# Second-layer normalisation moments gathered per block during the pass, with the block schedules of passes 0 and 2 moved and new Vector-engine ordering waits

A Trainium2 kernel in raw Bass, reviewed for correctness before it was run.

## The reference

~~~python
import numpy as np
import jax
import jax.numpy as jnp
def _softmax(x, axis=-1):
    return jax.nn.softmax(x, axis=axis)
def _gelu(x):
    return jax.nn.gelu(x, approximate=True)
def _silu(x):
    return jax.nn.silu(x)
def _sigmoid(x):
    return jax.nn.sigmoid(x)
def _layernorm(x, axis=-1, eps=1e-05):
    m = jnp.mean(x, axis=axis, keepdims=True)
    v = jnp.var(x, axis=axis, keepdims=True)
    return (x - m) / jnp.sqrt(v + eps)
def _scatter_add(tgt, idx, src, axis=0):
    return tgt.at[idx].add(src)
def _segment_sum(src, seg, n):
    return jax.ops.segment_sum(src, seg, n)
kernel_name = 'mk_gnn_resnorm_d4_gnn_r8_f2c5f4'
def setup_inputs(seed: int=0):
    np.random.seed(seed)
    _w = jnp.asarray
    def _rec_inputs():
        import jax
        import jax.numpy as jnp
        _gk = jax.random.key(seed)
        x = -0.000202 + 1 * jax.random.normal(jax.random.fold_in(_gk, 1), (12500, 64), jnp.float32)
        src = jax.random.randint(jax.random.fold_in(_gk, 2), (200000,), 0, 12500, jnp.int32)
        dst = jax.random.randint(jax.random.fold_in(_gk, 3), (200000,), 0, 12500, jnp.int32)
        _o = jnp.argsort(dst, stable=True)
        src = src[_o]
        dst = dst[_o]
        edge_attr_64 = -5.16925e-05 + 1.00005 * jax.random.normal(jax.random.fold_in(_gk, 11), (200000, 64), jnp.float32)
        edge_type_8 = jax.random.randint(jax.random.fold_in(_gk, 13), (200000,), 0, 8, jnp.int32)
        edge_weight = jax.random.uniform(jax.random.fold_in(_gk, 14), (200000,), jnp.float32, 0.0, 0.999999)
        return (x, src, dst, edge_attr_64, edge_type_8, edge_weight)
    x, src, dst, edge_attr_64, edge_type_8, edge_weight = _rec_inputs()
    def _L0_gnn_setup():
        import jax, jax.numpy as jnp
        import numpy as np
        N = 12500
        E = 200000
        D_IN = 64
        D_OUT = 64
        key = jax.random.key(seed)
        k1, k2, k3, k4, k5 = jax.random.split(key, 5)
        x = jax.random.normal(k1, (N, D_IN), dtype=jnp.float32)
        edge_index = jax.random.randint(k2, (2, E), 0, N, dtype=jnp.int32)
        edge_weight = jax.random.uniform(k3, (E,), dtype=jnp.float32)
        gain = float(np.sqrt(2.0))
        limit = gain * float(np.sqrt(6.0 / (D_IN + D_OUT)))
        W_self = jax.random.uniform(k4, (D_OUT, D_IN), minval=-limit, maxval=limit, dtype=jnp.float32)
        W_neigh = jax.random.uniform(k5, (D_OUT, D_IN), minval=-limit, maxval=limit, dtype=jnp.float32)
        bias = jnp.zeros((D_OUT,), dtype=jnp.float32)
        return {'x': x, 'edge_index': edge_index, 'edge_weight': edge_weight, 'W_self': W_self, 'W_neigh': W_neigh, 'bias': bias}
    _L0_gnn_all = _L0_gnn_setup()
    _L0_gnn_in = {k: v for k, v in _L0_gnn_all.items() if k in ('W_self', 'W_neigh', 'bias')}
    del _L0_gnn_all
    def _L1_gnn_setup():
        import jax, jax.numpy as jnp
        import numpy as np
        N_NODES = 12500
        N_EDGES = 200000
        D = 64
        key = jax.random.key(seed)
        ks = jax.random.split(key, 7)
        x = jax.random.normal(ks[0], (N_NODES, D), dtype=jnp.float32)
        edge_index = jax.random.randint(ks[1], (2, N_EDGES), 0, N_NODES, dtype=jnp.int64)
        edge_attr = jax.random.normal(ks[2], (N_EDGES, D), dtype=jnp.float32)
        s = 1.0 / np.sqrt(D)
        W1 = jax.random.normal(ks[3], (D, D), dtype=jnp.float32) * s
        b1 = jnp.zeros((D,), dtype=jnp.float32)
        W2 = jax.random.normal(ks[4], (D, D), dtype=jnp.float32) * s
        b2 = jnp.zeros((D,), dtype=jnp.float32)
        return {'x': x, 'edge_index': edge_index, 'edge_attr': edge_attr, 'W1': W1, 'b1': b1, 'W2': W2, 'b2': b2}
    _L1_gnn_all = _L1_gnn_setup()
    _L1_gnn_in = {k: v for k, v in _L1_gnn_all.items() if k in ('W1', 'b1', 'W2', 'b2')}
    del _L1_gnn_all
    def _L2_gnn_setup():
        import jax, jax.numpy as jnp
        import numpy as np
        N_NODES = 12500
        N_EDGES = 200000
        IN_F = 64
        OUT_F = 64
        BN_EPS = 1e-05
        LRELU_SLOPE = 0.01
        key = jax.random.key(seed)
        k1, k2, k3, k4 = jax.random.split(key, 4)
        node_features = jax.random.normal(k1, (N_NODES, IN_F), dtype=jnp.float32)
        edge_index = jax.random.randint(k2, (2, N_EDGES), 0, N_NODES, dtype=jnp.int64)
        W = jax.random.normal(k3, (OUT_F, 2 * IN_F), dtype=jnp.float32) * 0.08
        b = jax.random.normal(k4, (OUT_F,), dtype=jnp.float32) * 0.01
        gamma = jnp.ones((OUT_F,), dtype=jnp.float32)
        beta = jnp.zeros((OUT_F,), dtype=jnp.float32)
        return {'node_features': node_features, 'edge_index': edge_index, 'W': W, 'b': b, 'gamma': gamma, 'beta': beta}
    _L2_gnn_all = _L2_gnn_setup()
    _L2_gnn_in = {k: v for k, v in _L2_gnn_all.items() if k in ('W', 'b', 'gamma', 'beta')}
    del _L2_gnn_all
    def _L3_gnn_setup():
        import jax, jax.numpy as jnp
        import numpy as np
        NEG_SLOPE = 0.2
        def _gat_relation(x, src, dst, mask, N, Wr, a_src, a_dst, br):
            h = x @ Wr
            s = h @ a_src
            d = h @ a_dst
            e = jax.nn.leaky_relu(s[src] + d[dst], negative_slope=NEG_SLOPE)
            e = jnp.where(mask, e, -jnp.inf)
            m = jax.ops.segment_max(e, dst, num_segments=N)
            w = jnp.where(mask, jnp.exp(e - m[dst]), 0.0)
            denom = jax.ops.segment_sum(w, dst, num_segments=N)
            alpha = w / denom[dst]
            msg = alpha[:, None] * h[src]
            return jax.ops.segment_sum(msg, dst, num_segments=N) + br
        key = jax.random.key(seed)
        ks = jax.random.split(key, 9)
        N, E, D, F, R = (12500, 200000, 64, 64, 8)
        x = jax.random.normal(ks[0], (N, D), dtype=jnp.float32)
        edge_index = jax.random.randint(ks[1], (2, E), 0, N, dtype=jnp.int32)
        edge_type = jax.random.randint(ks[2], (E,), 0, R, dtype=jnp.int32)
        W_self = jax.random.normal(ks[3], (D, F), dtype=jnp.float32) * 0.1
        b_self = jax.random.normal(ks[4], (F,), dtype=jnp.float32) * 0.1
        W = jax.random.normal(ks[5], (R, D, F), dtype=jnp.float32) * 0.1
        att_src = jax.random.normal(ks[6], (R, F), dtype=jnp.float32) * 0.1
        att_dst = jax.random.normal(ks[7], (R, F), dtype=jnp.float32) * 0.1
        bias = jax.random.normal(ks[8], (R, F), dtype=jnp.float32) * 0.1
        return {'x': x, 'edge_index': edge_index, 'edge_type': edge_type, 'W_self': W_self, 'b_self': b_self, 'W': W, 'att_src': att_src, 'att_dst': att_dst, 'bias': bias}
    _L3_gnn_all = _L3_gnn_setup()
    _L3_gnn_in = {k: v for k, v in _L3_gnn_all.items() if k in ('W_self', 'b_self', 'W', 'att_src', 'att_dst', 'bias')}
    del _L3_gnn_all
    return {'x': x, 'src': src, 'dst': dst, 'edge_attr_64': edge_attr_64, 'edge_type_8': edge_type_8, 'edge_weight': edge_weight, 'L0_gnn_W_self': _L0_gnn_in['W_self'], 'L0_gnn_W_neigh': _L0_gnn_in['W_neigh'], 'L0_gnn_bias': _L0_gnn_in['bias'], 'L1_gnn_W1': _L1_gnn_in['W1'], 'L1_gnn_b1': _L1_gnn_in['b1'], 'L1_gnn_W2': _L1_gnn_in['W2'], 'L1_gnn_b2': _L1_gnn_in['b2'], 'L2_gnn_W': _L2_gnn_in['W'], 'L2_gnn_b': _L2_gnn_in['b'], 'L2_gnn_gamma': _L2_gnn_in['gamma'], 'L2_gnn_beta': _L2_gnn_in['beta'], 'L3_gnn_W_self': _L3_gnn_in['W_self'], 'L3_gnn_b_self': _L3_gnn_in['b_self'], 'L3_gnn_W': _L3_gnn_in['W'], 'L3_gnn_att_src': _L3_gnn_in['att_src'], 'L3_gnn_att_dst': _L3_gnn_in['att_dst'], 'L3_gnn_bias': _L3_gnn_in['bias']}
def reference(x, src, dst, edge_attr_64, edge_type_8, edge_weight, L0_gnn_W_self, L0_gnn_W_neigh, L0_gnn_bias, L1_gnn_W1, L1_gnn_b1, L1_gnn_W2, L1_gnn_b2, L2_gnn_W, L2_gnn_b, L2_gnn_gamma, L2_gnn_beta, L3_gnn_W_self, L3_gnn_b_self, L3_gnn_W, L3_gnn_att_src, L3_gnn_att_dst, L3_gnn_bias):
    import jax
    import jax.numpy as jnp
    def _L0_gnn_ref(x, edge_index, edge_weight, W_self, W_neigh, bias):
        import jax, jax.numpy as jnp
        import numpy as np
        N = 12500
        E = 200000
        D_IN = 64
        D_OUT = 64
        src, dst = (edge_index[0], edge_index[1])
        n = x.shape[0]
        msg = x[src] * edge_weight[:, None]
        agg = jax.ops.segment_sum(msg, dst, num_segments=n)
        w_sum = jax.ops.segment_sum(edge_weight, dst, num_segments=n)
        w_sum = jnp.maximum(w_sum, 1e-08)
        neigh = agg / w_sum[:, None]
        out = x @ W_self.T + neigh @ W_neigh.T + bias
        norm = jnp.linalg.norm(out, axis=-1, keepdims=True)
        return out / jnp.maximum(norm, 1e-12)
    def _L1_gnn_ref(x, edge_index, edge_attr, W1, b1, W2, b2):
        import jax, jax.numpy as jnp
        import numpy as np
        N_NODES = 12500
        N_EDGES = 200000
        D = 64
        src = edge_index[0]
        dst = edge_index[1]
        msg = jax.nn.relu(x[src] + edge_attr)
        agg = jax.ops.segment_sum(msg, dst, num_segments=x.shape[0])
        h = x + agg
        h = jax.nn.relu(h @ W1 + b1)
        return h @ W2 + b2
    def _L2_gnn_ref(node_features, edge_index, W, b, gamma, beta):
        import jax, jax.numpy as jnp
        import numpy as np
        N_NODES = 12500
        N_EDGES = 200000
        IN_F = 64
        OUT_F = 64
        BN_EPS = 1e-05
        LRELU_SLOPE = 0.01
        src, dst = (edge_index[0], edge_index[1])
        x_i = node_features[dst]
        x_j = node_features[src]
        msg_in = jnp.concatenate([x_i, x_j - x_i], axis=-1)
        msg = msg_in @ W.T + b
        h = jax.ops.segment_sum(msg, dst, num_segments=node_features.shape[0])
        mean = jnp.mean(h, axis=0)
        var = jnp.mean(jnp.square(h - mean), axis=0)
        h_bn = gamma * (h - mean) * jax.lax.rsqrt(var + BN_EPS) + beta
        return jnp.where(h_bn >= 0, h_bn, LRELU_SLOPE * h_bn)
    def _L3_gnn_ref(x, edge_index, edge_type, W_self, b_self, W, att_src, att_dst, bias):
        import jax, jax.numpy as jnp
        import numpy as np
        NEG_SLOPE = 0.2
        def _gat_relation(x, src, dst, mask, N, Wr, a_src, a_dst, br):
            h = x @ Wr
            s = h @ a_src
            d = h @ a_dst
            e = jax.nn.leaky_relu(s[src] + d[dst], negative_slope=NEG_SLOPE)
            e = jnp.where(mask, e, -jnp.inf)
            m = jax.ops.segment_max(e, dst, num_segments=N)
            w = jnp.where(mask, jnp.exp(e - m[dst]), 0.0)
            denom = jax.ops.segment_sum(w, dst, num_segments=N)
            alpha = w / denom[dst]
            msg = alpha[:, None] * h[src]
            return jax.ops.segment_sum(msg, dst, num_segments=N) + br
        N = x.shape[0]
        R = W.shape[0]
        loops = jnp.arange(N, dtype=edge_index.dtype)
        src = jnp.concatenate([edge_index[0], loops])
        dst = jnp.concatenate([edge_index[1], loops])
        ones_loops = jnp.ones((N,), dtype=bool)
        out = x @ W_self + b_self
        for r in range(R):
            mask = jnp.concatenate([edge_type == r, ones_loops])
            out = out + _gat_relation(x, src, dst, mask, N, W[r], att_src[r], att_dst[r], bias[r])
        return out
    edge_index = jnp.stack([src, dst])
    x = _layernorm(x + _L0_gnn_ref(x, edge_index, edge_weight, L0_gnn_W_self, L0_gnn_W_neigh, L0_gnn_bias), axis=-1)
    x = _layernorm(x + _L1_gnn_ref(x, edge_index, edge_attr_64, L1_gnn_W1, L1_gnn_b1, L1_gnn_W2, L1_gnn_b2), axis=-1)
    x = _layernorm(x + _L2_gnn_ref(x, edge_index, L2_gnn_W, L2_gnn_b, L2_gnn_gamma, L2_gnn_beta), axis=-1)
    x = _layernorm(x + _L3_gnn_ref(x, edge_index, edge_type_8, L3_gnn_W_self, L3_gnn_b_self, L3_gnn_W, L3_gnn_att_src, L3_gnn_att_dst, L3_gnn_bias), axis=-1)
    return x
_drawn_inputs = setup_inputs
def setup_inputs(seed=0):
    import zlib
    import numpy as np
    out = dict(_drawn_inputs(seed))
    spreads = {'L0_gnn_bias': (0.0, 0.691),
     'L1_gnn_b1': (0.0, 0.514),
     'L1_gnn_b2': (0.0, 0.379),
     'L2_gnn_gamma': (1.0, 0.2),
     'L2_gnn_beta': (0.0, 0.1)}
    factors = {'edge_weight': 31.324, 'L2_gnn_b': 8.0, 'L0_gnn_W_neigh': 3.001}
    for name, (base, spread) in spreads.items():
        noise = np.random.default_rng([zlib.crc32(name.encode()), seed]).standard_normal(out[name].shape)
        drawn = base * np.exp(spread * noise) if base else spread * noise
        out[name] = jnp.asarray(drawn.astype(out[name].dtype))
    for name, factor in factors.items():
        out[name] = (out[name] * factor).astype(out[name].dtype)
    return out
~~~

## The kernel before

This version passed the check below.

Parts that the change does not touch are left out, as marked.

~~~python
import concourse.bass as bass
from concourse import mybir
from contextlib import ExitStack
N, E, D, R = 12500, 200000, 64, 8
P, S = 128, 8
GE = P * S
G = -(-E // GE)
EP = G * GE
Q = 4
IT = G // Q
W = 128
NW = -(-N // W)
NP = NW * W
FW = 32
BT = 7
NB = NW // BT
BC = BT * W
HB = BC // 2
TAIL = N - (NB - 1) * BC
TAIL_TILES, TAIL_ROWS = TAIL // W, TAIL % W
HROW = 72
T = EP // P
SG = G // 2
CH = 14
NCH = G // CH
CR = CH * R
H = 64
L = GE + 2 * H
LB = L + 8
LAG = 2 * CH + 4
BODY = 2 * CH
SETTLE = 2
BREAK = 2.0 ** 100
BIG = 1e37
NS_ROOTS = 4
NO_EDGE = -1e30
HE = GE // 2
EPS_LN = 1e-5
WEIGHTS = [("ws65", (65, 64)), ("wn", (64, 64)), ("w1", (64, 64)), ("b1", (64, 1)), ("w2b", (65, 64)),
# ... lines 40 to 42 left out
def program(nc, x, src_p, dst_p, type_p, weight_p, dst_f, type_f, dst_c, dst_w, type_w, edge_attr, weights, out):
    f32, i32, i16, bf16 = mybir.dt.float32, mybir.dt.int32, mybir.dt.int16, mybir.dt.bfloat16
    ALU, ACT, AX = mybir.AluOpType, mybir.ActivationFunctionType, mybir.AxisListType
    dram = lambda n, s, d=f32: nc.dram_tensor(n, s, d, kind="Internal").ap()
# ... lines 47 to 52 left out
    with ExitStack() as ctx:
        sb = lambda n, s, d=f32: ctx.enter_context(nc.sbuf_tensor(n, s, d))
        ps = lambda n, s: ctx.enter_context(nc.psum_tensor(n, s, f32))
        sem = lambda n: ctx.enter_context(nc.semaphore(n))
# ... lines 57 to 84 left out
        wcols, wrows, wones = sb("wcols", [SG, 6, 2]), sb("wrows", [1, 8, G]), sb("wones", [1, G])
        wint = sb("wint", [1, 3, G], i32)
        xs, xt = sb("xs", [128, 2, BT, D]), sb("xt", [128, 2, BC])
        work = sb("work", [128, 4 * LB])
        def part_of(buf, at, *shape):
            size = 1
            for n in shape:
                size *= n
            flat, names = buf[:, at:at + size], "abc"[:len(shape)]
            return flat.rearrange(f"p ({' '.join(names)}) -> p {' '.join(names)}", **dict(zip(names, shape)))
        xd = part_of(work, 0, 2, BT, D + 1)
        ya, yb = part_of(work, 910, BT, D), part_of(work, 1358, BT, D)
        yo, stage = part_of(work, 1806, 2, BT, D), part_of(work, 2702, 2, BC)
        r1, r2 = sb("r1", [128, BT]), sb("r2", [128, BT])
        sd, self_w = sb("sd", [128, BT, 2 * R]), sb("self_w", [128, BT, R])
        bn, bnm = sb("bn", [D, 25, 6]), sb("bnm", [D, 6])
        trip_flat, scan_flat = trip[0:P, :], trip_s[0:P, :]
        dtab3 = trip_s[:, :].bitcast(bf16).rearrange("p (w v c k r) -> p w v c k r", w=NW, v=2, c=2, k=3)
        dtab_v = [dtab, part_of(sum_t, 9000, NW, 2 * R)]
        src_i, type_i, dst_i = [trip_flat.bitcast(i32)[:, k * T:(k + 1) * T] for k in range(3)]
        dstn_i = scan_flat.bitcast(i32)[:, 0:T + H]
        dst16 = scan_flat[:, 2 * T:2 * T + T // 2].bitcast(i16)
        stat_i = oh[0:SG, :, :, :].rearrange("p a s w -> p (a s w)")[:, 0:2 * GE].bitcast(i32)
        stat_i = stat_i.rearrange("p (a e) -> p a e", a=2)
        self_h = [part_of(buf, 0, BT, R, D) for buf in (trip, trip_s)]
        self_y = [part_of(buf, BT * R * D, BT, D) for buf in (trip, trip_s)]
        hst = sum_t[:, 0:2 * BT * R * HROW].rearrange("p (u t r c) -> p u t r c", u=2, t=BT, r=R)
        score = part_of(trip, 0, G + 2, 2, S)
        near_dst, near_type = dtab[:, :, :].rearrange("p w c -> p (w c)")[0:CR, 0:LB], trip[0:CR, 3168:3168 + LB]
        near_dst_i, near_type_i = near_dst.bitcast(i32), near_type.bitcast(i32)
        edge_s, self_s, best = [work[0:CR, k * LB:(k + 1) * LB] for k in range(1, 4)]
# ... lines 116 to 171 left out
        NS = 6
# ... lines 173 to 200 left out
        class Chain:
# ... lines 202 to 206 left out
            def add(self, ins):
                ins.then_inc(self.s, 1)
                self.n += 1
            def wait(self):
                self.eng.wait_ge(self.s, self.n)
            def __call__(self, ins):
                self.add(ins)
                self.wait()
        def wait_reg(eng, s, v):
            eng.wait_ge(s, v)
# ... lines 217 to 239 left out
        def block_of(it, c):
# ... lines 241 to 243 left out
            return j, it * 2 + k, k % 2
        def live(c):
            return c < 2 * BODY
        def slot_turn(it, c):
# ... lines 248 to 285 left out
        def by_tile(ap, width):
            return bc(ap.unsqueeze(2), P, S, width)
        def nodes(b, width=BC, at=0):
            return bass.ds(b * BC + at, width)
        X = [x, x1_d, x2_d, x2_d, x3_d, x3_d]
        Y = {0: x1_d, 1: x2_d, 3: x3_d, 5: out}
        NI = NB // 2
        stored = {0: 0, 1: 1, 3: 2, 4: 3, 5: 4}
        @block.sync
        def _(sp):
# ... lines 296 to 453 left out
            with sp.If(out_of_order(sp)):
# ... lines 455 to 516 left out
                for u in range(2):
                    sp.dma_start(gat[:, u, :, :].rearrange("p s c -> p (s c)"), he_d[u, :, :]).then_inc(s_held[u], 16)
                with sp.Fori(1, G // 2) as it:
                    for u in range(2):
# ... lines 521 to 576 left out
        def _(act):
# ... lines 578 to 585 left out
            def stage_in(n, width):
                def copies(it, u, b):
                    wait_reg(act, s_mm[n], b + 1)
                    nc.scalar.activation(stage[0:width, u, :], sum_t[0:width, nodes(b)], ACT.Copy)
                    if n == 5:
                        return take_turned(n, u, b)
                    wait_reg(act, s_tr[n], b + 1)
                    nc.scalar.activation(xt[0:D, u, :], p_tr_flat[0:D, 0:BC], ACT.Copy).then_inc(s_stage[n], 1)
                return copies
            def take_turned(n, u, b):
# ... lines 596 to 598 left out
                nc.scalar.activation(xt[0:D, u, pairs:pairs + W], turn_bank[n][u][0:D, pairs:pairs + W], ACT.Copy)\
                    .then_inc(s_stage[n], 1)
            def roots(n, per):
                at = list(roots_upto).index(n)
                nc.scalar.activation(root_table[:, at:at + 1], eps_col[:, 0:1], ACT.Sqrt)
                def take(it, u, b):
                    for k in range(per):
                        square_root(n, b, k, per)
                return take
            def shared(n):
                at = list(roots_upto).index(n)
                nc.scalar.activation(root_table[:, at:at + 1], eps_col[:, 0:1], ACT.Sqrt)
            def stage0(it, u, b):
                wait_for(act, s_block, b + 1)
                copies0(it, u, b)
            copies0 = stage_in(0, D + 2)
            def pass0(it, c):
                j, b, u = block_of(it, c)
                if c == 0:
                    shared(0)
                if j == 2:
                    stage0(it, u, b)
                if j == 6:
                    square_root(0, b, 0, 2)
                if j == 10:
                    square_root(0, b, 1, 2)
            def hidden_rows(u, b):
                wait_for(act, s_mid[1], b + 1)
                for h, bank in ((0, p_a), (1, p_b)):
                    ins = nc.scalar.activation(xt[0:D, u, h * HB:(h + 1) * HB], bank[0:D, 0, 0:HB], ACT.Relu,
                                               bias=wt["b1"][:, 0:1])
                ins.then_inc(s_act[1], 1)
            def pass1(it, c):
                j, b, u = block_of(it, c)
                if live(c):
                    t = it * BODY + c
                    wait_for(act, s_pre, t + 1)
                    nc.scalar.activation(msg[:, c % 2, :, 0:D], ea[:, c % Q, :, :], ACT.Relu).then_inc(s_msg, 1)
                    wait_for(act, s_msg, t + (G + 1))
                    act.sem_inc(s_free[c % Q], 1)
                if c == 0:
                    shared(1)
                if j == 4:
                    hidden_rows(u, b)
                if j == 8:
                    square_root(1, b, 0, 1)
            def turn2(u, b):
                wait_for(act, s_mm[2], b + 1)
                wait_for(act, s_tr[2], b + 3)
                nc.scalar.activation(stage[0:D + 1, u, :], p_tr_flat[0:D + 1, 0:BC], ACT.Copy)\
                    .then_inc(s_stage[2], 1)
            def pass2(it, c):
                j, b, u = block_of(it, c)
                if j == 3:
                    turn2(u, b)
            for take in (pass0, pass1, pass2):
                behind_the_pass(act, take)
            def layers34():
                act.wait_ge(s_bn, 1)
                nc.scalar.activation(bnm[:, 2:3], bnm[:, 1:2], ACT.Sqrt, bias=eps_col[0:D, 0:1]).then_inc(s_bnr, 1)
                act.wait_ge(s_bn, 2)
                def scale_shift(it, u, b):
                    wait_reg(act, s_mid[3], b + 1)
                    nc.scalar.activation(stage[0:D, u, :], sum_t[0:D, nodes(b)], ACT.Identity,
                                         bias=bnm[:, 4:5], scale=bnm[:, 3:4]).then_inc(s_act[3], 1)
                two_step(act, scale_shift, roots(3, 1))
                act.wait_ge(s_zero, 1)
                def turned(it, u, b):
                    wait_reg(act, s_mm[4], b + 1)
                    take_turned(4, u, b)
                def even_tiles(it, u, b):
# ... lines 670 to 688 left out
            def landed(it, i):
                q, t = i % Q, it * BODY + i
                wait_for(act, s_gat[q], it * (128 * BODY // Q) + 128 * (i // Q + 1 + 3 * IT))
                act.dma_start(he_d[bass.ds(t, 1), :, :].rearrange("a p e -> (a p) e"),
                              gat[:, q, :, :].rearrange("p s c -> p (s c)")).then_inc(s_hest[q], 16)
                nc.scalar.activation(score[0:P, bass.ds(t + 1, 1), 0, :].rearrange("p a s -> p (a s)"),
                                     gat[:, q, :, D], ACT.Copy).then_inc(s_scan_copy, 1)
            def weigh(it, i, lo_a):
                a, u = it * BODY + (i - LAG), i % 2
# ... lines 698 to 732 left out
            with act.If(out_of_order(act)):
# ... lines 734 to 743 left out
                def hidden(it, u, b):
                    wait_reg(act, s_mid[1], b + 1)
                    for h, bank in ((0, p_a), (1, p_b)):
                        ins = nc.scalar.activation(xt[0:D, u, h * HB:(h + 1) * HB], bank[0:D, u, 0:HB], ACT.Relu,
                                                   bias=wt["b1"][:, 0:1])
                    ins.then_inc(s_act[1], 1)
                two_step(act, hidden, roots(1, 1))
                with act.Fori(0, NI) as it:
                    for u in range(2):
                        b = act.snap(it * 2 + u)
                        wait_reg(act, s_mm[2], b + 1)
                        wait_reg(act, s_tr[2], b + 3)
                        nc.scalar.activation(stage[0:D + 1, u, :], p_tr_flat[0:D + 1, 0:BC], ACT.Copy)\
                            .then_inc(s_stage[2], 1)
                layers34()
                with act.Fori(0, IT) as it:
                    for q in range(Q):
                        t = act.snap(it * Q + q)
                        wait_reg(act, s_gat[q], it * 128 + 128 * (1 + 3 * IT))
                        act.dma_start(he_d[bass.ds(t, 1), :, :].rearrange("a p e -> (a p) e"),
                                      gat[:, q, :, :].rearrange("p s c -> p (s c)")).then_inc(s_hest[q], 16)
                        nc.scalar.activation(score[0:P, bass.ds(t + 1, 1), 0, :].rearrange("p a s -> p (a s)"),
                                             gat[:, q, :, D], ACT.Copy).then_inc(s_scan_copy, 1)
                        wait_reg(act, s_scan_copy, it * Q + (q + 1))
                        wait_reg(act, s_hest[q], it * 16 + 16)
# ... lines 769 to 781 left out
        def _(pe):
# ... lines 783 to 795 left out
            pe.wait_ge(s_falls, 1)
            nc.tensor.matmul(p_b[0:1, 1, 0:P], falls[:, 0:1], ident[0:P, 0:P], start=True, stop=True).then_inc(s_rows, 1)
            pe.wait_ge(s_win, 1)
            pe.wait_ge(s_patch, 64)
# ... lines 800 to 817 left out
            def turn_rows(n):
                def take(it, u, b):
                    wait_reg(pe, s_xs[u], it * 16 + 16 * (1 + NI * n))
                    wait_reg(pe, s_stage[n], b + 1)
                    transposes(n, D, lambda t: xs[:, u, t, :])
                return take
            def turn_pairs(n):
                def take(it, u, b):
                    wait_reg(pe, s_xs[u], it * 16 + 16 * (1 + NI * n))
                    wait_reg(pe, s_stage[n], b + 1)
                    for t in range(0, BT, 2):
                        pair = xs[:, u, t:min(t + 2, BT), :].rearrange("p t d -> p (t d)")
# ... lines 830 to 841 left out
            def products0(it, u, b):
                wait_reg(pe, s_stage[0], b + 2)
                wait_reg(pe, s_xfree[0], b + 1)
                for t in range(BT):
                    nc.tensor.matmul(p_a[:, u, t * D:(t + 1) * D], tile(xt, u, t, D + 1), wt["ws65"][:, :],
                                     start=True, stop=True)
                    ins = nc.tensor.matmul(p_b[:, u, t * 66:(t + 1) * 66], tile(stage, u, t, 66), wn66[:, :],
                                           start=True, stop=True)
                ins.then_inc(s_mm[0], 1)
            def layer1(it, u, b):
                wait_reg(pe, s_xs[u], it * 16 + 16 * (1 + NI * 1))
                wait_reg(pe, s_stage[1], b + 1)
                transposes(1, D, lambda t: xs[:, u, t, :])
                wait_reg(pe, s_stage[1], b + 2)
                wait_reg(pe, s_xfree[1], b + 1)
                for h, bank in ((0, p_a), (1, p_b)):
                    ins = nc.tensor.matmul(bank[0:D, u, 0:HB], wt["w1"][:, :],
                                           stage[0:D, u, h * HB:(h + 1) * HB], start=True, stop=True)
                ins.then_inc(s_mid[1], 1)
            def layer2(it, u, b):
                wait_reg(pe, s_act[1], b + 1)
                for t in range(BT):
                    ins = nc.tensor.matmul(p_a[:, u, t * D:(t + 1) * D], tile(xt, u, t, D + 1),
                                           wt["w2b"][:, :], start=True, stop=True)
                ins.then_inc(s_mm[1], 1)
            def add_up(n, it, c, width, lhs):
                t = it * BODY + c
                if n < 2:
# ... lines 870 to 878 left out
            def turn_block(n, it, c, u, b):
                wait_for(pe, s_xs[u], it * 16 + 16 * ((c - CH - SETTLE) // CH // 2 + 1 + NI * n))
                wait_for(pe, s_stage[n], b + 1)
                transposes(n, D, lambda t: xs[:, u, t, :])
            def pass0(it, c):
# ... lines 884 to 888 left out
                if j == 3:
                    wait_for(pe, s_stage[0], b + 2)
                    wait_for(pe, s_xfree[0], b + 2)
                    for t in range(BT):
                        nc.tensor.matmul(p_a[:, 0, t * D:(t + 1) * D], tile(xt, u, t, D + 1), wt["ws65"][:, :],
                                         start=True, stop=True)
                        ins = nc.tensor.matmul(p_b[:, 0, t * 66:(t + 1) * 66], tile(stage, u, t, 66), wn66[:, :],
                                               start=True, stop=True)
                    ins.then_inc(s_mm[0], 1)
            def pass1(it, c):
                j, b, u = block_of(it, c)
# ... lines 900 to 903 left out
                if j == 3:
                    wait_for(pe, s_stage[1], b + 2)
                    wait_for(pe, s_xfree[1], b + 2)
                    for h, bank in ((0, p_a), (1, p_b)):
                        ins = nc.tensor.matmul(bank[0:D, 0, 0:HB], wt["w1"][:, :],
                                               stage[0:D, u, h * HB:(h + 1) * HB], start=True, stop=True)
                    ins.then_inc(s_mid[1], 1)
                if j == 5:
                    wait_for(pe, s_act[1], b + 1)
                    for t in range(BT):
                        ins = nc.tensor.matmul(p_a[:, 0, t * D:(t + 1) * D], tile(xt, u, t, D + 1),
                                               wt["w2b"][:, :], start=True, stop=True)
                    ins.then_inc(s_mm[1], 1)
            def pass2(it, c):
                j, b, u = block_of(it, c)
                if live(c):
                    add_up(2, it, c, D, lambda s: gat[:, c % Q, s, 0:D])
                if j == 2:
                    wait_for(pe, s_act[2], b + 1)
                    wait_for(pe, s_stage[2], b + 1)
                    transposes(2, D + 1, lambda t: xd[:, u, t, :])
                if j == 4:
                    wait_for(pe, s_stage[2], b + 2)
                    wait_for(pe, s_mid[2], b + 2)
                    wait_for(pe, s_block, b + (1 + NB))
                    for h, bank in ((0, p_a), (1, p_b)):
                        nc.tensor.matmul(bank[0:D, 0, 0:HB], wd65[:, :], stage[0:D + 1, u, h * HB:(h + 1) * HB],
                                         start=True, stop=False)
                        ins = nc.tensor.matmul(bank[0:D, 0, 0:HB], wj66[:, :], sum_t[0:D + 2, nodes(b, HB, h * HB)],
                                               start=False, stop=True)
                    ins.then_inc(s_mm[2], 1)
            for take in (pass0, pass1, pass2):
                behind_the_pass(pe, take)
            def layer3():
                with pe.Fori(0, NI) as it:
                    for u in range(2):
                        b = pe.snap(it * 2 + u)
                        wait_reg(pe, s_mid[3], b + 3)
                        wait_reg(pe, s_xfree[3], b + 1)
                        for t in range(BT):
                            ins = nc.tensor.transpose(p_b[:, u, t * D:(t + 1) * D], tile(xt, u, t, D), ident[0:D, 0:D])
                        ins.then_inc(s_mm[3], 1)
            layer3()
            def products4(it, u, b):
                wait_reg(pe, s_stage[4], b + 2)
                wait_reg(pe, s_xfree[4], b + 2)
                for t in range(BT):
# ... lines 951 to 1017 left out
            with pe.If(out_of_order(pe)):
# ... lines 1019 to 1035 left out
                with pe.Fori(0, NI) as it:
                    for u in range(2):
                        b = pe.snap(it * 2 + u)
                        wait_reg(pe, s_act[2], b + 1)
                        wait_reg(pe, s_stage[2], b + 1)
                        transposes(2, D + 1, lambda t: xd[:, u, t, :])
                        wait_reg(pe, s_stage[2], b + 2)
                        wait_reg(pe, s_mid[2], b + 1)
                        for h, bank in ((0, p_a), (1, p_b)):
                            nc.tensor.matmul(bank[0:D, u, 0:HB], wd65[:, :], stage[0:D + 1, u, h * HB:(h + 1) * HB],
                                             start=True, stop=False)
                            ins = nc.tensor.matmul(bank[0:D, u, 0:HB], wj66[:, :], sum_t[0:D + 2, nodes(b, HB, h * HB)],
                                                   start=False, stop=True)
                        ins.then_inc(s_mm[2], 1)
                layer3()
                two_step(pe, turn_pairs(4), products4)
# ... lines 1052 to 1060 left out
            def products5(it, u, b):
                wait_reg(pe, s_stage[5], b + 2)
                wait_reg(pe, s_xfree[5], b + 2)
                for t in range(BT):
                    nc.tensor.matmul(y_bank[t % 2][:, t // 2, :], tile(stage, u, t, HROW + 1), ident_b[:, :],
                                     start=(t < 2), stop=False)
                for t in range(BT):
                    ins = nc.tensor.matmul(y_bank[t % 2][:, t // 2, 0:D], turned_tile(u, t), wself2[half(t), :],
                                           start=False, stop=(t >= BT - 2))
                ins.then_inc(s_mid[5], 1)
                all_relations(5, u, b)
            two_step(pe, turn_pairs(5), products5)
        @block.vector
        def _(dve):
# ... lines 1075 to 1113 left out
            for table in range(3):
# ... lines 1115 to 1119 left out
                for c, rowv in enumerate((first, more, before)):
                    ch.add(vec.tensor_copy(wint[:, c, :], rowv))
                ch.wait()
                ch(vec.tensor_single_scalar(wint[:, 0, :], wint[:, 0, :], 7, op=ALU.logical_shift_left))
                ch(vec.tensor_single_scalar(wint[:, 2, :], wint[:, 2, :], 16, op=ALU.logical_shift_left))
# ... lines 1125 to 1190 left out
            def sum_pass(n, width, prepare, done=None):
# ... lines 1192 to 1194 left out
                with dve.Fori(0, IT) as it:
                    for q in range(Q):
# ... lines 1197 to 1200 left out
                        if done:
                            done(q)
                vec.memset(r1[:, :], 0.0).then_inc(s_sum[4 if n == 5 else n], 1)
            def weighted(it, q, g):
                wait_reg(dve, s_gat[q], it * 16 * S + 16 * S)
# ... lines 1206 to 1211 left out
            def layer_norm(n, b, u):
# ... lines 1213 to 1217 left out
                dve.sem_inc(s_sqrt_in, 1)
                wait_reg(dve, s_sqrt, b * (2 if n == 0 else 1) + (roots_upto[n] + (2 if n == 0 else 1)))
                ch(vec.reciprocal(r2[:, :], r2[:, :]))
                wait_reg(dve, s_yfree[n], b + 1)
# ... lines 1222 to 1244 left out
            def loaded(n, it, c, u):
                wait_for(dve, s_xs[u], it * 16 + 16 * ((c - CH - SETTLE) // CH // 2 + 1 + NI * n))
            def add_up(n, it, c, width):
                t = it * BODY + (c - 1)
                if c % BODY == 0:
# ... lines 1250 to 1262 left out
                ch.add(vec.tensor_copy(numbers, iota[0:P, :]))
                ch(vec.memset(sum_t[0:max(width, D + 2), :], 0.0))
            def pass0(it, c):
                j, b, u = block_of(it, c)
                ch.start()
                if live(c):
                    t, q = it * BODY + c, c % Q
                    wait_for(dve, s_gat[q], it * (128 * BODY // Q) + 128 * (c // Q + 1))
                    w = of_group(edge_w, t)
                    vec.tensor_copy(msg[:, c % 2, :, D], w)
                    vec.tensor_tensor(msg[:, c % 2, :, 0:D], gat[:, q, :, 0:D], by_tile(w, D), ALU.mult)\
                        .then_inc(s_msg, 1)
                    one_hots(0, it, c)
                    wait_for(dve, s_msg, t + 1)
                    dve.sem_inc(s_free[q], 1)
                if 1 <= c <= 2 * BODY:
                    ins = add_up(0, it, c, D + 2)
                    if j == 1:
                        ins.then_inc(s_block, 1)
                        wait_for(dve, s_block, b + 1)
                    else:
                        ch(ins)
                elif j == 1:
                    vec.memset(r1[0:1, 0:1], 0.0).then_inc(s_block, 1)
                if j == 4:
                    wait_for(dve, s_mm[0], b + 3)
                    nb = bank(p_b, 0, D + 2)
                    ch.add(vec.tensor_copy(deg[:, bass.ds(b * BT, BT)], nb[:, :, D + 1]))
                    ch(vec.tensor_scalar_max(r1[:, :], nb[:, :, D], 1e-8))
                    ch(vec.reciprocal(r1[:, :], r1[:, :]))
                    ch(vec.tensor_tensor(ya[:, :, :], nb[:, :, 0:D], spread(r1), ALU.mult))
# ... lines 1294 to 1304 left out
                if j == 8:
                    centre_and_square()
                if j == 9:
                    square_sum(r2)
                if j == 11:
                    normal_rows(0, 2, b, u)
            def pass1(it, c):
                j, b, u = block_of(it, c)
                ch.start()
                if live(c):
                    q = c % Q
                    wait_for(dve, s_gat[q], it * (128 * BODY // Q) + 128 * (c // Q + 1 + IT))
                    wait_for(dve, s_ea[q], it * (16 * BODY // Q) + 16 * (c // Q + 1))
                    vec.tensor_tensor(ea[:, q, :, :], ea[:, q, :, :], gat[:, q, :, 0:D], ALU.add).then_inc(s_pre, 1)
                    one_hots(1, it, c)
                if 1 <= c <= 2 * BODY:
                    ch(add_up(1, it, c, D))
                if j == 2:
                    wait_for(dve, s_tr[1], b + 1)
                    vec.tensor_tensor(stage[0:D, u, :], p_tr_flat[0:D, 0:BC], sum_t[0:D, nodes(b)], ALU.add)\
                        .then_inc(s_stage[1], 1)
                if j == 6:
                    wait_for(dve, s_mm[1], b + 3)
                    loaded(1, it, c, u)
                    ch(vec.tensor_tensor(yn, bank(p_a, 0, D), xs[:, u, :, :], ALU.add))
                    dve.sem_inc(s_xfree[1], 1)
                    centre_and_square()
                if j == 7:
                    square_sum(r2)
                if j == 9:
                    normal_rows(1, 1, b, u)
            def pass2(it, c):
                j, b, u = block_of(it, c)
                ch.start()
                if live(c):
                    one_hots(2, it, c)
                if 1 <= c <= 2 * BODY:
                    ins = add_up(2, it, c, D)
                    if j == 1:
                        ins.then_inc(s_block, 1)
                        wait_for(dve, s_block, b + (1 + NB))
                    else:
                        ch(ins)
                    dve.sem_inc(s_free[(c - 1) % Q], 1)
                elif j == 1:
                    vec.memset(r1[0:1, 0:1], 0.0).then_inc(s_block, 1)
                if j == 1:
                    loaded(2, it, c, u)
                    wait_for(dve, s_tr[2], b + 1)
                    dv = deg[:, bass.ds(b * BT, BT)]
                    vec.tensor_copy(xd[:, u, :, D], dv)
                    vec.tensor_tensor(xd[:, u, :, 0:D], xs[:, u, :, :], bc(dv.unsqueeze(2), 128, BT, D), ALU.mult)\
                        .then_inc(s_act[2], 1)
                if j == 2:
                    wait_for(dve, s_act[2], b + 1)
                    dve.sem_inc(s_xfree[2], 1)
                if j == 5:
                    wait_for(dve, s_mm[2], b + 3)
                    vec.tensor_copy(sum_t[0:D, nodes(b, HB)], p_a[0:D, 0, 0:HB])
                    vec.tensor_copy(sum_t[0:D, nodes(b, HB, HB)], p_b[0:D, 0, 0:HB]).then_inc(s_mid[2], 1)
            for n, width, take in ((0, D + 2, pass0), (1, D, pass1), (2, D, pass2)):
                start_pass(n, width)
                behind_the_pass(dve, take)
            def finish(n, p):
                def residual(it, u, b):
                    ch.start()
                    wait_reg(dve, s_mm[n], b + 3)
                    wait_reg(dve, s_xs[u], it * 16 + 16 * (1 + NI * n))
                    ch(vec.tensor_tensor(ya[:, :, :], bank(p, u, D), xs[:, u, :, :], ALU.add))
                    dve.sem_inc(s_xfree[n], 1)
                    layer_norm(n, b, u)
                return residual
            def layers34():
                dve.wait_ge(s_mid[2], NB + 2)
                ch.start()
                for c in range(25):
                    ch.add(vec.bn_stats(out=bn[:, c, :], in_=sum_t[0:D, c * (N // 25):(c + 1) * (N // 25)]))
                ch.wait()
                ch(vec.bn_aggr(out=bnm[:, 0:2], in_=bn[:, :, :].rearrange("d c k -> d (c k)")))
                dve.sem_inc(s_bn, 1)
                dve.wait_ge(s_bnr, 1)
                ch(vec.reciprocal(bnm[:, 3:4], bnm[:, 2:3]))
                ch(vec.tensor_tensor(bnm[:, 3:4], bnm[:, 3:4], wt["gamma"][:, :], ALU.mult))
                ch(vec.tensor_tensor(bnm[:, 4:5], bnm[:, 0:1], bnm[:, 3:4], ALU.mult))
                ch(vec.tensor_tensor(bnm[:, 4:5], wt["beta"][:, :], bnm[:, 4:5], ALU.subtract))
                dve.sem_inc(s_bn, 1)
                def leaky(it, u, b):
                    wait_reg(dve, s_act[3], b + 1)
                    vec.scalar_tensor_tensor(out=xt[0:D, u, :], in0=stage[0:D, u, :], scalar=0.01,
                                             in1=stage[0:D, u, :], op0=ALU.mult, op1=ALU.max).then_inc(s_mid[3], 1)
                two_step(dve, leaky, finish(3, p_b))
                ch.start()
                dve.wait_ge(s_y[3], NB)
                for u in range(2):
                    ch(vec.memset(hst[:, u, :, :, D + 1:HROW], 0.0))
                dve.sem_inc(s_zero, 1)
                with dve.Fori(0, NI) as it:
                    for u in range(2):
# ... lines 1403 to 1405 left out
                        for k in range(2):
                            ch.add(vec.tensor_copy(sd[:, k:BT:2, :], sd_bank[k]))
                        ch.wait()
                        dve.sem_inc(s_xfree[4], 1)
                        wait_reg(dve, s_yfree[4], b + 1)
# ... lines 1411 to 1491 left out
            def own_scores(k):
                wait_for(dve, s_evict, k + 1)
                for at, n, bank in ((H, GE, p_tr_flat[0:CR, :]), (0, H, p_a[0:CR, 0, 0:H]), (H + GE, H, p_a[0:CR, 0, H:2 * H])):
                    part = edge_s[:, at:at + n].rearrange("q (p s) -> q s p", s=S)
                    ch.add(vec.scalar_tensor_tensor(out=part, in0=part, scalar=0.2, in1=bank.rearrange("q (s p) -> q s p", s=S),
                                                    op0=ALU.mult, op1=ALU.max))
                ch.wait()
                dve.sem_inc(s_leaky, 1)
                ch(vec.tensor_tensor(edge_s[:, 0:L], edge_s[:, 0:L], best[:, 0:L], ALU.add))
# ... lines 1501 to 1627 left out
            with dve.If(out_of_order(dve)):
# ... lines 1629 to 1636 left out
                with dve.Fori(0, NI) as it:
                    for u in range(2):
                        b = dve.snap(it * 2 + u)
                        ch.start()
                        wait_reg(dve, s_mm[0], b + 3)
                        own, nb = bank(p_a, u, D), bank(p_b, u, D + 2)
                        ch.add(vec.tensor_copy(deg[:, bass.ds(b * BT, BT)], nb[:, :, D + 1]))
# ... lines 1644 to 1658 left out
                def prepare1(it, q, g):
                    wait_reg(dve, s_gat[q], it * 128 + 128 * (1 + IT))
                    wait_reg(dve, s_ea[q], it * 16 + 16)
                    vec.tensor_tensor(ea[:, q, :, :], ea[:, q, :, :], gat[:, q, :, 0:D], ALU.add).then_inc(s_pre, 1)
                sum_pass(1, D, prepare1)
                def add_sums(it, u, b):
                    wait_reg(dve, s_tr[1], b + 1)
                    vec.tensor_tensor(stage[0:D, u, :], p_tr_flat[0:D, 0:BC], sum_t[0:D, nodes(b)], ALU.add)\
                        .then_inc(s_stage[1], 1)
                two_step(dve, add_sums, finish(1, p_a))
                def prepare2(it, q, g):
                    pass
                sum_pass(2, D, prepare2, lambda q: dve.sem_inc(s_free[q], 1))
                def scale_rows(it, u, b):
                    wait_reg(dve, s_xs[u], it * 16 + 16 * (1 + NI * 2))
                    wait_reg(dve, s_tr[2], b + 1)
                    dv = deg[:, bass.ds(b * BT, BT)]
                    vec.tensor_copy(xd[:, u, :, D], dv)
                    vec.tensor_tensor(xd[:, u, :, 0:D], xs[:, u, :, :], bc(dv.unsqueeze(2), 128, BT, D), ALU.mult)\
                        .then_inc(s_act[2], 1)
                    wait_reg(dve, s_act[2], b + 1)
                    dve.sem_inc(s_xfree[2], 1)
                def keep_h(it, u, b):
                    wait_reg(dve, s_mm[2], b + 3)
                    vec.tensor_copy(sum_t[0:D, nodes(b, HB)], p_a[0:D, u, 0:HB])
                    vec.tensor_copy(sum_t[0:D, nodes(b, HB, HB)], p_b[0:D, u, 0:HB]).then_inc(s_mid[2], 1)
                two_step(dve, scale_rows, keep_h)
                layers34()
                dve.wait_ge(s_table, 4)
                with dve.Fori(0, G // 2) as it:
                    for u in range(2):
                        ch.start()
                        look(dve.snap(it * 2 + u), u, it * 16 + 16, lambda: None)
                vec.memset(r1[:, :], 0.0).then_inc(s_sum[4], 1)
                ch.start()
                dve.wait_ge(s_alphad, 32)
                ch(vec.memset(dtab[:, :, :], NO_EDGE))
                any_order(0)
                ch.start()
                ch(vec.tensor_tensor(any_max, any_max, any_self, ALU.max))
                ch(vec.tensor_tensor(any_self, any_self, any_max, ALU.subtract))
                dve.sem_inc(s_again_exp, 1)
                dve.wait_ge(s_exp, 1)
# ... lines 1702 to 1712 left out
            def scale_self(it, u, b, behind=None):
                ch.start()
                wait_reg(dve, s_mid[5], b + 1)
                for k in range(2):
                    ch.add(vec.tensor_scalar(self_w[:, k:BT:2, :], y_bank[k][:, :, D:HROW], -1.0, 1.0, ALU.mult, ALU.add))
                wait_reg(dve, s_xs[u], it * 16 + 16 * (1 + NI * 5))
                for k in range(2):
                    ch.add(vec.tensor_tensor(self_y[u][:, k:BT:2, :], xs[:, u, k:BT:2, :], y_bank[k][:, :, 0:D], ALU.add))
                ch.wait()
                dve.sem_inc(s_xfree[5], 1)
                for t in range(BT):
# ... lines 1724 to 1761 left out
def kernel(**inputs):
# ... lines 1763 to 1767 left out
    def given(name, a):
        a = np.ascontiguousarray(a)
        arrays[f"in_{name}"] = a
        return nc.dram_tensor(f"in_{name}", a.shape, mybir.dt.from_np(a.dtype), kind="ExternalInput").ap()
# ... lines 1772 to 1799 left out
    out = nc.dram_tensor("out", (N, D), mybir.dt.float32, kind="ExternalOutput").ap()
# ... lines 1801 to 1803 left out
~~~

## The change

The batch-norm statistics of layer 2 were 25 `bn_stats` calls run after the whole pass. They now run block by block behind the edge sums, two half-blocks of 448 columns each, so that only `bn_aggr` remains at the layer boundary. Block work in passes 0 and 2 moves a step earlier where its inputs allow, and the Vector engine now waits for readers of a block before it adds further sums. The fallback path for out-of-order edges still takes all the moments at once, through `layers34(True)`.

~~~diff
--- before.py
+++ after.py
@@ -96,9 +96,9 @@
         ya, yb = part_of(work, 910, BT, D), part_of(work, 1358, BT, D)
         yo, stage = part_of(work, 1806, 2, BT, D), part_of(work, 2702, 2, BC)
         r1, r2 = sb("r1", [128, BT]), sb("r2", [128, BT])
         sd, self_w = sb("sd", [128, BT, 2 * R]), sb("self_w", [128, BT, R])
-        bn, bnm = sb("bn", [D, 25, 6]), sb("bnm", [D, 6])
+        bn, bnm = sb("bn", [D, 2 * NB, 6]), sb("bnm", [D, 6])
         trip_flat, scan_flat = trip[0:P, :], trip_s[0:P, :]
         dtab3 = trip_s[:, :].bitcast(bf16).rearrange("p (w v c k r) -> p w v c k r", w=NW, v=2, c=2, k=3)
         dtab_v = [dtab, part_of(sum_t, 9000, NW, 2 * R)]
         src_i, type_i, dst_i = [trip_flat.bitcast(i32)[:, k * T:(k + 1) * T] for k in range(3)]
@@ -615,9 +615,9 @@
             def pass0(it, c):
                 j, b, u = block_of(it, c)
                 if c == 0:
                     shared(0)
-                if j == 2:
+                if j == 1:
                     stage0(it, u, b)
                 if j == 6:
                     square_root(0, b, 0, 2)
                 if j == 10:
@@ -648,9 +648,9 @@
                 nc.scalar.activation(stage[0:D + 1, u, :], p_tr_flat[0:D + 1, 0:BC], ACT.Copy)\
                     .then_inc(s_stage[2], 1)
             def pass2(it, c):
                 j, b, u = block_of(it, c)
-                if j == 3:
+                if j == 1:
                     turn2(u, b)
             for take in (pass0, pass1, pass2):
                 behind_the_pass(act, take)
             def layers34():
@@ -915,15 +915,9 @@
                                                wt["w2b"][:, :], start=True, stop=True)
                     ins.then_inc(s_mm[1], 1)
             def pass2(it, c):
                 j, b, u = block_of(it, c)
-                if live(c):
-                    add_up(2, it, c, D, lambda s: gat[:, c % Q, s, 0:D])
-                if j == 2:
-                    wait_for(pe, s_act[2], b + 1)
-                    wait_for(pe, s_stage[2], b + 1)
-                    transposes(2, D + 1, lambda t: xd[:, u, t, :])
-                if j == 4:
+                if j == 3:
                     wait_for(pe, s_stage[2], b + 2)
                     wait_for(pe, s_mid[2], b + 2)
                     wait_for(pe, s_block, b + (1 + NB))
                     for h, bank in ((0, p_a), (1, p_b)):
@@ -931,8 +925,14 @@
                                          start=True, stop=False)
                         ins = nc.tensor.matmul(bank[0:D, 0, 0:HB], wj66[:, :], sum_t[0:D + 2, nodes(b, HB, h * HB)],
                                                start=False, stop=True)
                     ins.then_inc(s_mm[2], 1)
+                if live(c):
+                    add_up(2, it, c, D, lambda s: gat[:, c % Q, s, 0:D])
+                if j == 1:
+                    wait_for(pe, s_act[2], b + 1)
+                    wait_for(pe, s_stage[2], b + 1)
+                    transposes(2, D + 1, lambda t: xd[:, u, t, :])
             for take in (pass0, pass1, pass2):
                 behind_the_pass(pe, take)
             def layer3():
                 with pe.Fori(0, NI) as it:
@@ -1274,8 +1274,10 @@
                         .then_inc(s_msg, 1)
                     one_hots(0, it, c)
                     wait_for(dve, s_msg, t + 1)
                     dve.sem_inc(s_free[q], 1)
+                if j == 2:
+                    wait_for(dve, s_stage[0], b + 2)
                 if 1 <= c <= 2 * BODY:
                     ins = add_up(0, it, c, D + 2)
                     if j == 1:
                         ins.then_inc(s_block, 1)
@@ -1316,8 +1318,10 @@
                     wait_for(dve, s_gat[q], it * (128 * BODY // Q) + 128 * (c // Q + 1 + IT))
                     wait_for(dve, s_ea[q], it * (16 * BODY // Q) + 16 * (c // Q + 1))
                     vec.tensor_tensor(ea[:, q, :, :], ea[:, q, :, :], gat[:, q, :, 0:D], ALU.add).then_inc(s_pre, 1)
                     one_hots(1, it, c)
+                if j == 3:
+                    wait_for(dve, s_stage[1], b + 2)
                 if 1 <= c <= 2 * BODY:
                     ch(add_up(1, it, c, D))
                 if j == 2:
                     wait_for(dve, s_tr[1], b + 1)
@@ -1332,35 +1336,46 @@
                 if j == 7:
                     square_sum(r2)
                 if j == 9:
                     normal_rows(1, 1, b, u)
+            def block_moments(b):
+                last = isinstance(b, int) and b == NB - 1
+                for h in range(2):
+                    width = TAIL - HB if last and h else HB
+                    ch.add(vec.bn_stats(out=bn[:, bass.ds(b * 2 + h, 1), :].rearrange("d a k -> d (a k)"),
+                                        in_=sum_t[0:D, nodes(b, width, h * HB)]))
             def pass2(it, c):
                 j, b, u = block_of(it, c)
                 ch.start()
+                if j == 6:
+                    block_moments(b)
                 if live(c):
                     one_hots(2, it, c)
+                if j == 3:
+                    wait_for(dve, s_mm[2], b + 3)
+                if j == 5:
+                    wait_for(dve, s_mid[2], b + 3)
                 if 1 <= c <= 2 * BODY:
                     ins = add_up(2, it, c, D)
-                    if j == 1:
+                    if j == 2:
                         ins.then_inc(s_block, 1)
                         wait_for(dve, s_block, b + (1 + NB))
                     else:
                         ch(ins)
                     dve.sem_inc(s_free[(c - 1) % Q], 1)
-                elif j == 1:
+                elif j == 2:
                     vec.memset(r1[0:1, 0:1], 0.0).then_inc(s_block, 1)
-                if j == 1:
+                if j == 0:
                     loaded(2, it, c, u)
                     wait_for(dve, s_tr[2], b + 1)
                     dv = deg[:, bass.ds(b * BT, BT)]
                     vec.tensor_copy(xd[:, u, :, D], dv)
                     vec.tensor_tensor(xd[:, u, :, 0:D], xs[:, u, :, :], bc(dv.unsqueeze(2), 128, BT, D), ALU.mult)\
                         .then_inc(s_act[2], 1)
-                if j == 2:
+                if j == 1:
                     wait_for(dve, s_act[2], b + 1)
                     dve.sem_inc(s_xfree[2], 1)
-                if j == 5:
-                    wait_for(dve, s_mm[2], b + 3)
+                if j == 4:
                     vec.tensor_copy(sum_t[0:D, nodes(b, HB)], p_a[0:D, 0, 0:HB])
                     vec.tensor_copy(sum_t[0:D, nodes(b, HB, HB)], p_b[0:D, 0, 0:HB]).then_inc(s_mid[2], 1)
             for n, width, take in ((0, D + 2, pass0), (1, D, pass1), (2, D, pass2)):
                 start_pass(n, width)
@@ -1373,14 +1388,15 @@
                     ch(vec.tensor_tensor(ya[:, :, :], bank(p, u, D), xs[:, u, :, :], ALU.add))
                     dve.sem_inc(s_xfree[n], 1)
                     layer_norm(n, b, u)
                 return residual
-            def layers34():
+            def layers34(all_moments=False):
                 dve.wait_ge(s_mid[2], NB + 2)
                 ch.start()
-                for c in range(25):
-                    ch.add(vec.bn_stats(out=bn[:, c, :], in_=sum_t[0:D, c * (N // 25):(c + 1) * (N // 25)]))
-                ch.wait()
+                if all_moments:
+                    for b in range(NB):
+                        block_moments(b)
+                    ch.wait()
                 ch(vec.bn_aggr(out=bnm[:, 0:2], in_=bn[:, :, :].rearrange("d c k -> d (c k)")))
                 dve.sem_inc(s_bn, 1)
                 dve.wait_ge(s_bnr, 1)
                 ch(vec.reciprocal(bnm[:, 3:4], bnm[:, 2:3]))
@@ -1682,9 +1698,9 @@
                     wait_reg(dve, s_mm[2], b + 3)
                     vec.tensor_copy(sum_t[0:D, nodes(b, HB)], p_a[0:D, u, 0:HB])
                     vec.tensor_copy(sum_t[0:D, nodes(b, HB, HB)], p_b[0:D, u, 0:HB]).then_inc(s_mid[2], 1)
                 two_step(dve, scale_rows, keep_h)
-                layers34()
+                layers34(True)
                 dve.wait_ge(s_table, 4)
                 with dve.Fori(0, G // 2) as it:
                     for u in range(2):
                         ch.start()
~~~

## The check

The check is the build for the chip, then a run in the instruction-level simulator with its race detector on. The run must end, and the outputs must be finite and agree with the reference within bounds. The ways it can end:

A. it passes
B. a data race: two accesses to the same memory (SBUF, PSUM or DRAM) that nothing orders, a PSUM bank conflict among them
C. a semaphore race: a wait that different increments can meet, or an increment or clear that is not ordered with a wait and can change what the wait sees
D. deadlock or hang: instructions wait on each other for ever, whether the build finds the cycle, the simulator stops, or the run times out
E. NaN or inf turns up in an output or on the way
F. wrong values: finite, but they differ from the reference by more than the check allows
G. a read of memory that was never written or still holds another tile's data, or an access out of bounds
H. the build refuses the kernel: no space, an operand or instruction that the hardware rules do not allow, or a check of the builder such as low-precision accumulation
I. the chip stops the program with an error

## The review, before the run

Constants: G = 196, BODY = 28, CH = 14, SETTLE = 2, NB = 14, BC = 896, HB = 448, TAIL = 852. `block_of` is partly hidden. Its return value and the `loaded` formula imply j = (c-16) mod 14 and k = (c-16)//14. The steps c = 44..71 at it = 5 then give blocks 12 and 13.

**Moments, coverage and operands.** Thirteen blocks of 896 plus 448 + 404 make 12500 columns. Each `bn_stats` takes at most 448 columns, against 500 before. The 28 slots match `bn` as `[D, 2 * NB, 6]`. Dynamic `bass.ds(b * 2 + h, 1)` followed by a rearrange already occurs with `score` and `he_d`. The short last half needs b to be a Python int in the tail, which the `isinstance` test expects. `bn` grows by 72 bytes per partition.

**Reads of `sum_t`.** `bn_stats` runs at j == 6. The copies at j == 4 increment `s_mid[2]`, and j == 5 waits for `b + 3` whether or not c is live. That is safe.

**Pass 2 semaphores.**
- `xd` is written at j == 0 after `s_tr[2] >= b + 1`, and PE transposes at j == 1 after `s_act[2]`.
- ACT turns at j == 1 after `s_tr[2] >= b + 3`. PE multiplies at j == 3 after `s_stage[2]`, `s_mid[2]` and `s_block`, the last now raised at j == 2.
- DVE waits for `s_mm[2] >= b + 3` at j == 3, before `add_up(c-1)`. The PE product now precedes PE's `add_up(c)`, so it does not need that eviction. No cycle appears.
- `p_a` and `p_b` are released by `s_mid[2]`, and `p_tr` by `s_stage[2]`.

**Passes 0 and 1.** The pass 0 wait on `s_stage[0] >= b + 2` needs PE's turn and ACT's copy. DVE has already issued `msg` and `one_hots(c)`, so PE can proceed unless there is only one sum bank and the turn comes late. The pass 1 wait is on DVE's own increment from j == 2.

**Chain `ch`, the least trusted place.** `block_moments` issues two `ch.add` calls and never waits. It depends on a later `ch(ins)` in the same step, and that call sits under `if 1 <= c <= 2 * BODY`, so c <= 56.
- Blocks before 13 reach j == 6 at c = 22, 36 or 50, block 12 at c = 50. In each, `ch(add_up)` waits for a count of 3 that includes both statistics.
- Block 13 reaches j == 6 at c = 16 + 42 + 6 = 64. `live(64)` is false, `add_up` is skipped, and no `ch` wait follows.

At c = 65 the next statement is `ch.start()`. Its body is hidden, but a chain whose Python count restarts in every loop trip must reset its semaphore. Every other visible use closes the chain with a wait first. Here the sequencer can clear the semaphore while two `bn_stats` still owe it increments.

The remaining steps contain only more starts. `layers34()` then waits for `s_mid[2] >= NB + 2`, which the j == 4 copies satisfied and which says nothing about `bn_stats`. It starts the chain again, skips the wait inside `if all_moments:`, and issues `ch(vec.bn_aggr(...))`. Late increments from block 13 can meet that wait for 1 before `bn_aggr` finishes.

`bn_aggr` also reads slots 26 and 27 with no wait after their writers. The Trainium skill's "VectorE: DVE Perf Modes" page says the pipeline drain does not make a same-engine read-after-write safe. So a data race lies behind the semaphore race, but the clear at c = 65 comes earlier. The fallback path has its own `ch.wait()` and is sound.

**Numerics.** If ordered, unequal half-blocks should aggregate correctly provided `bn_stats` carries counts. NaN could appear only if `bn_aggr` really ran before slots 26 and 27 were written.

Chances: A 11%, B 25%, C 52%, D 5%, E 1%, F 2%, G 1%, H 2%, I 1%.

Forecast: C

## The result

The version read memory that it had not written, or went out of bounds.

~~~text
RuntimeError: Attempt to read data for sbuf tensor bnm (id: 76) accessed memory that's uninitialized
~~~

## The repair

A later version passed the same check. Against the failing version:

~~~diff
--- before.py
+++ after.py
@@ -1342,18 +1342,19 @@
                 for h in range(2):
                     width = TAIL - HB if last and h else HB
                     ch.add(vec.bn_stats(out=bn[:, bass.ds(b * 2 + h, 1), :].rearrange("d a k -> d (a k)"),
                                         in_=sum_t[0:D, nodes(b, width, h * HB)]))
             def pass2(it, c):
                 j, b, u = block_of(it, c)
                 ch.start()
                 if j == 6:
                     block_moments(b)
+                    ch.wait()
                 if live(c):
                     one_hots(2, it, c)
                 if j == 3:
                     wait_for(dve, s_mm[2], b + 3)
                 if j == 5:
                     wait_for(dve, s_mid[2], b + 3)
                 if 1 <= c <= 2 * BODY:
                     ins = add_up(2, it, c, D)
                     if j == 2:
~~~

## Why

**The fault.** In the Vector engine's pass 2, `block_moments(b)` issues two `bn_stats` through `ch.add`. Each adds one to the chain's semaphore when it completes, and nothing in `block_moments` waits for them. In the code shown, the only close is a later `ch(ins)` in the same step, under `if 1 <= c <= 2 * BODY:`. With BODY = 28 that means c up to 56.

**Which block escapes.** Take j as (c - 16) mod 14, as the review inferred from `loaded`; the body of `block_of` is not shown in full, nor is `behind_the_pass`, so the range of the last steps is the review's inference too. At it = 5, block 12 reaches j == 6 at c = 50, where `ch(ins)` still waits for everything added so far. Block 13 reaches j == 6 at c = 16 + 42 + 6 = 64. There `live(c)` is false and the `add_up` branch is skipped, so two `bn_stats` are left open. The steps c = 65 to 71 have j from 7 to 13, and for these the code shown holds only `ch.start()`.

**How the message arises.**
1. `layers34()` runs `dve.wait_ge(s_mid[2], NB + 2)`. The copies at j == 4 already met it, at c = 62, so it says nothing about the statistics.
2. `ch.start()` begins a new count. The change moved the 25 calls and their `ch.wait()` away, and `all_moments` is false here.
3. `ch(vec.bn_aggr(...))` therefore waits for a count of 1. An increment from either open `bn_stats` can supply it while `bn_aggr` is unfinished.
4. `dve.sem_inc(s_bn, 1)` then tells the Scalar engine that the mean and variance are ready.
5. The Scalar engine passes `act.wait_ge(s_bn, 1)` and reads `bnm[:, 1:2]` for its `Sqrt`. In the code shown, `bn_aggr` is the only earlier writer of `bnm`, so the bytes are still unwritten.

This matches "sbuf tensor bnm (id: 76) accessed memory that's uninitialized". The `Sqrt` is the first reader in order, because the vector `reciprocal` waits for `s_bnr`, which the `Sqrt` raises. The later chain waits in `layers34` could also be up to two counts too early.

**The repair.** Its single line is `ch.wait()` after `block_moments(b)`. Both increments must arrive before the step goes on, so no later `ch.start()` finds one outstanding. In the code shown, the count of 1 in `layers34` can then come only from `bn_aggr`. The same line also orders the writes of `bn` slots 26 and 27 before `bn_aggr` reads them. This is a cure and not a silencing of the check, since the wait covers exactly the instructions that were open. For blocks 0 to 12 the later `ch(ins)` already waited for both statistics; there the new line moves that wait ahead of the same step's `one_hots` and `add_up`. The repair has no other line.

The fallback path was not exposed: `layers34(True)` issues all 28 statistics and then runs its own `ch.wait()`.

**What the evidence leaves open.** The message names neither the engine nor the column. The body of `Chain.start` is left out, so the reading that it resets the count without draining rests on the failure and on the one-line repair. Why the race detector did not report the chain semaphore before this read is not shown either.

## On a chip

It could do harm there: if the same early increment lets the `Sqrt` read before `bn_aggr` has written, the Scalar engine takes the square root of whatever bytes `bnm` held, and layer 2's normalisation can be wrong with nothing in the code shown to report it. This rests on the code and on the Trainium skill's "PSUM — Partial Sum Buffer" page, which says the sequencer lets its own instructions run once earlier engine work is dispatched, before it completes. It was not run on a chip.

## The review in hindsight

The review named the cause: block 13's two `bn_stats` at c = 64 have no chain wait behind them, and "Late increments from block 13 can meet that wait for 1 before `bn_aggr` finishes." It chose another letter, C, and gave G 1%.

It stopped one line short. The next statement is `dve.sem_inc(s_bn, 1)`, and its waiter is the `Sqrt` that reads `bnm[:, 1:2]`. No earlier write to `bnm` appears, so an early pass can mean an unwritten read. The review looked for unwritten data only in the input: "NaN could appear only if `bn_aggr` really ran before slots 26 and 27 were written". The output `bnm` was the tensor at risk.

It also ranked the outcomes by "the clear at c = 65 comes earlier", while noting that the body of `ch.start()` is hidden. The letter thus rested on how an unseen clear would be reported, while the consequence that could be followed in visible lines was left untraced.

## What to carry to other kernels

When work moves from one place into a software pipeline, check that the wait closing it still runs in the last trips, where guards such as `1 <= c <= 2 * BODY` switch off the call that closes it in the earlier trips. An increment left open across a counter restart can satisfy the next wait in place of the instruction that wait was meant for. After finding such an early wait, follow the signal it releases to the first reader on another engine, and ask whether the bytes read there were ever written.
